# A change to a kernel

A Trainium2 kernel in raw Bass. Each change is traced through the code before it is run; then its result is given, and at the end why.

## The inputs

From the reference program:

~~~python
kernel_name = 'mk_macaron_d1_jaxref_r8_57b42b'
~~~

The reference program's inputs, by name, type and shape:

~~~text
L0_attn_x: float32 [32, 256, 128]
L0_attn_W_qk: float32 [128, 256]
L0_attn_b_qk: float32 [256]
L0_attn_W_v: float32 [128, 256]
L0_attn_b_v: float32 [256]
L0_attn_W_g: float32 [128, 256]
L0_attn_b_g: float32 [256]
L0_attn_W_o: float32 [256, 128]
L0_attn_b_o: float32 [128]
L0_ffn_Wfc_s: float32 [128, 512]
L0_ffn_bfc_s: float32 [512]
L0_ffn_Wproj_s: float32 [512, 128]
L0_ffn_bproj_s: float32 [128]
L0_ffn_Wr: float32 [128, 8]
L0_ffn_Wfc: float32 [8, 128, 512]
L0_ffn_bfc: float32 [8, 512]
L0_ffn_Wproj: float32 [8, 512, 128]
L0_ffn_bproj: float32 [8, 128]
~~~

## The kernel

This version passes the check below. Parts that the changes do not touch are left out, as marked.

~~~python
import math
from contextlib import ExitStack
import numpy as np
import concourse.bass as bass
from concourse import mybir
F32 = mybir.dt.float32
F32R = mybir.dt.float32r
U32 = mybir.dt.uint32
I32 = mybir.dt.int32
ALU = mybir.AluOpType
ACT = mybir.ActivationFunctionType
AX = mybir.AxisListType
ds = bass.ds
P = 128
SEQ = 256
TB = SEQ // P
HEADS, KD, VD = 16, 8, 16
VB = HEADS * VD
HID = 512
NE = 8
EX = NE + 1
JOB = 512
SUB = JOB // P
CH = HID // P
TOKENS = 32 * SEQ
SEQS = TOKENS // SEQ
BLOCKS = TOKENS // P
HALF = BLOCKS // 2
TILES = TOKENS // JOB
GRAIN = JOB // 2
MOST = TOKENS // 2 // GRAIN
PAIR_JOBS = NE // 2
HALF_JOBS = -(-(TOKENS // GRAIN + NE - 1) // 2)
ENTRIES = HALF_JOBS + PAIR_JOBS
JOBS = 2 * HALF_JOBS
LN_EPS = 1e-5
RMS_EPS = float(np.finfo(np.float32).eps)
DENOM_LO, DENOM_HI = 1.0, 50000.0
UP_RING, G_RING = 3, 8
PAIRS = HEADS // 2
QUADS, A_RING = HEADS // 4, 2
ROUTE, PLACE = 12, 42
HALF_TILES = TILES // 2
UP_SETS, STAGES = 3, 3
TURN_AT, SPLIT_AT = (3, 1), 4
COUNT_AT, PLACE_AT = (14, 5), (16, 7)
ROUTING_STEPS = ({12: 7, 13: 6, 15: 1, 17: 12, 18: 12, 19: 12}, {3: 5, 4: 8, 6: 1, 8: 18, 9: 18})
SHARED_FIRST = (TILES, 8)
BESIDE = (HALF_TILES, TILES - 2)
RESTORED = (14, 15, 8, 9, 10, 11, 12, 13)
LATE_SEQS, LATE_BY = 28, 4
LATE_COUNT, LATE_PLACE, LATE_SCATTER = 21, 22, 24
LATE_EACH = 4
LATE_FIRST = LATE_EACH * (SEQS - LATE_SCATTER)
LATE_STEPS = {**{(20, p): 2 for p in range(6)}, (20, 6): 1, (21, 6): 1, (22, 2): 1, (22, 6): 2, (22, 7): 4, (23, 0): 4, (23, 1): 4,
              (23, 2): 4, (23, 3): 3, (23, 4): 3, (23, 5): 2, (23, 6): 2, (23, 7): 3}
CAUSAL = 3 * P
ROW = 2 * HID
UP_ROW, UP_STRIDE = ROW + CH, ROW + 16
C_ID, C_BEFORE, C_IOTA = 0, P, 2 * P
C_LOWER = C_IOTA + NE
C_FULL = C_LOWER + NE * NE
C_EVEN = C_FULL + MOST
C_ENTRY = C_EVEN + PAIR_JOBS
C_END = C_ENTRY + 2 * ENTRIES
def job_order():
    shared = [("shared", t) for t in range(TILES)]
    pairs, whole = ([[("routed", HALF_JOBS * half + k) for k in ks] for half in range(2)]
                    for ks in (range(PAIR_JOBS), range(PAIR_JOBS, HALF_JOBS)))
# ... lines 70 to 75 left out
    for layer in range(2):
# ... lines 77 to 90 left out
def set_users(jobs):
    return {s: (job, i) for job in jobs for i, s in enumerate(job["sets"])}
def down_schedule(jobs):
    users, slots, last = set_users(jobs), {}, -1
    for s, (job, i) in sorted(users.items()):
        free = users[s - 2][0]["n"] + 2 if s >= 2 else 0
        at = min(max(job["n"], free, last + (i > 0)), job["n"] + 1)
        assert at >= free
        slots.setdefault(at, []).append(s)
        last = at
    return slots
def ffn_programs(nc, m):
    keep, pb, sem = m["keep"], m["bank"], m["sem"]
    stats = [keep(f"stats{i}", [P, SUB, 6]) for i in range(2)]
    mv = [keep(f"mv{i}", [P, SUB, 2]) for i in range(2)]
    veps, rstd = keep("veps", [P, SUB]), [keep(f"rstd{i}", [P, SUB]) for i in range(2)]
    shifted = [keep(f"shifted{i}", [P, SUB]) for i in range(2)]
    logits = keep("logits", [P, HALF, NE])
    gap, egap1 = keep("gap", [P, BLOCKS]), keep("egap1", [P, BLOCKS])
# ... lines 110 to 136 left out
    before = const[:, C_BEFORE:C_BEFORE + P]
    def xn_rows(n):
        return (m["xn_early"] if n < HALF else xn_late)[:, n % HALF, :]
    def up_parts(s):
        return w_up[s % UP_SETS][:, 0:HID], w_up[s % UP_SETS][:, HID:ROW]
# ... lines 142 to 163 left out
    cleared, stored, preset = [sem(f"cleared{i}") for i in range(2)], sem("stored"), sem("preset")
    shift_done = sem("shift_done")
    stats_step, var_eps, rstd_done, xn_done = sem("stats_step"), sem("var_eps"), sem("rstd_done"), sem("xn_done")
    xn_turned, xf_done, logits_done = sem("xn_turned"), sem("xf_done"), sem("logits_done")
    route, gap_done, egap_done, gate_step = sem("route"), sem("gap_done"), sem("egap_done"), sem("gate_step")
# ... lines 169 to 180 left out
    STATS = 2 * SUB
    counted_here = {"updates": 0, "combined": 0}
    def rows_of(dram, job):
        at = SUB * (job["k"] % HALF_JOBS)
        return dram[job["half"]][:, at:at + SUB, :]
    def nth_beside(layer, t):
        return t if layer == 0 else TILES + t - BESIDE[1]
    def wait_for_rows(engine, layer, t):
        if layer == 0:
            engine.wait_ge(xn_done, SUB * (t + 1))
        elif t < HALF_TILES:
            engine.wait_ge(late_xn, SUB * (t + 1))
        else:
            engine.wait_ge(xn_done, SUB * (TILES + RESTORED.index(t) + 1))
    def banks_of(q):
        return banks[q == 2]
    def up_weights_at(s):
        return 16 * (s // UP_SETS + 1)
    def gathers(layer, half):
        first = BLOCKS * (2 * layer + half)
        return range(first, first + BLOCKS)
    def block_and_choice(k):
        return k // BLOCKS % 2 * HALF + k % BLOCKS // 2, k % 2
    def sync_const(sp):
        sp.dma_start(const[:], m["const_dram"]).then_inc(loaded_const, 16)
# ... lines 206 to 229 left out
    def sync_save(sp, e):
        sp.wait_ge(w_lo_done, e + 1)
        sp.dma_start(m["up_rows"][:, e, 0:ROW], up_out[e % 2][:].rearrange("p i n -> p (i n)").bitcast(F32)).then_inc(up_saved[e % 2], 16)
    def sync_weights(sp, e):
        if e >= STAGES:
            sp.wait_ge(w_lo_done, e - STAGES + 1)
        up, down = m["w_dram"][e]
        sp.dma_start(stage[e % STAGES][:, 0:HID], up).then_inc(loaded_w[e % STAGES], 16)
        sp.dma_start(stage[e % STAGES][:, HID:].rearrange("p (c n) -> p c n", c=CH), down).then_inc(loaded_w[e % STAGES], 16)
    def sync_clear(sp, half):
        if half == 0:
            sp.wait_ge(preset, 2)
        for t in range(HALF_JOBS):
            sp.dma_start(m["x_slots"][half][:, SUB * t:SUB * (t + 1), :], y_rows[:]).then_inc(cleared[half], 16)
    def load_job(sp, job):
        ordinal = job["ordinal"]
        if ordinal >= 2:
            sp.wait_ge(x_turned, routed_jobs[ordinal - 2]["n"] + 1)
        sp.wait_ge(scattered[job["half"]], 16 * BLOCKS * (job["layer"] + 1))
        sp.dma_start(xj[ordinal % 2][:], rows_of(m["x_slots"], job)).then_inc(x_loaded[ordinal % 2], 16)
    def place_up(sp, job):
        sp.wait_ge(table_done, 2 * job["layer"] + job["half"] + 1)
        for at, s in enumerate(job["sets"]):
            e = sp.value_load(table[0:1, job["entry"] + at:job["entry"] + at + 1], min_val=1, max_val=NE)
            if s >= UP_SETS:
                sp.wait_ge(gelu_done, CH * (users[s - UP_SETS][0]["n"] + 1))
            sp.dma_start(w_up[s % UP_SETS][:].bitcast(F32), m["up_rows"][:, ds(e, 1), 0:UP_ROW].squeeze(1)).then_inc(up_ready[s % UP_SETS], 16)
    def sync_jobs(sp, layer):
        for job in of_layer[layer]:
            if job["routed"] and job["k"] % HALF_JOBS == 0:
                place_up(sp, job)
                load_job(sp, job)
            elif job["routed"]:
                load_job(sp, job)
                place_up(sp, job)
    def sync_store(sp, half):
        for t in range(half * TILES // 2, (half + 1) * TILES // 2):
            sp.wait_ge(combined, gathers(1, half)[0] + 2 * SUB * (t - half * TILES // 2 + 1))
            sp.wait_ge(x_updated, TILES + t + 1)
            sp.dma_start(m["out_dram"][:, SUB * t:SUB * (t + 1), :], x[:, SUB * t:SUB * (t + 1), :]).then_inc(stored, 16)
    def sync_end(sp):
        sp.wait_ge(stored, 16 * TILES)
        for half in range(2):
            sp.wait_ge(cleared[half], 16 * HALF_JOBS)
        sp.wait_ge(y_stored, 16 * 2 * JOBS)
    def turn_rows(pe, layer, t):
        at = nth_beside(layer, t)
        wait_for_rows(pe, layer, t)
        in_head = t < HALF_TILES
# ... lines 279 to 287 left out
    def score_rows(pe, layer, t):
        pe.wait_ge(xf_done, nth_beside(layer, t) + 1)
        if layer == 0 and t == HALF_TILES:
            pe.wait_ge(route, ROUTE + 3)
        for j in range(SUB):
            cols = slice((SUB * (t % HALF_TILES) + j) * NE, (SUB * (t % HALF_TILES) + j + 1) * NE)
            last = pe.matmul(logits_ps[:, cols], xf[t % 2 if t < HALF_TILES else 1][:, j * P:(j + 1) * P], wr[:], start=True, stop=True)
        last.then_inc(logits_done, 1)
    def count_rows(pe, q):
        pe.wait_ge(loaded_const, 16)
        pe.wait_ge(route, PLACE * q + ROUTE)
        for e in range(NE):
            last = pe.matmul(banks_of(q)["counts"][:, e:e + 1], chosen[:, e, :], ones[:, 0:1], start=True, stop=True)
        last.then_inc(counted, 1)
    def total_rows(pe, q):
        pe.wait_ge(route, PLACE * q + ROUTE + 2)
        pe.matmul(banks_of(q)["total"], ones[0:BLOCKS, :], counts[0:BLOCKS, :], start=True, stop=True).then_inc(totalled, 1)
    def place_rows(pe, q):
        position = banks_of(q)["position"]
        pe.wait_ge(route, PLACE * q + ROUTE + 2)
        pe.matmul(position, before, chosen.rearrange("p e c -> p (e c)"), start=True, stop=False)
        pe.matmul(position, ones[0:BLOCKS, :], ahead.rearrange("p e c -> p (e c)"), start=False, stop=True).then_inc(placed, 1)
    def tensor_route(pe):
        pe.wait_ge(loaded_small, 48)
        for t in range(HALF_TILES):
            turn_rows(pe, 0, t)
            if t:
                score_rows(pe, 0, t - 1)
        score_rows(pe, 0, HALF_TILES - 1)
        count_rows(pe, 0)
        total_rows(pe, 0)
        place_rows(pe, 0)
    def tensor_between(pe, layer, i):
        t = BESIDE[layer] + i - TURN_AT[layer]
        if BESIDE[layer] <= t - 1 < TILES:
            score_rows(pe, layer, t - 1)
        if BESIDE[layer] <= t < TILES:
            turn_rows(pe, layer, t)
        if i == COUNT_AT[layer]:
            count_rows(pe, 2 * layer + 1)
        if i == PLACE_AT[layer]:
            total_rows(pe, 2 * layer + 1)
            place_rows(pe, 2 * layer + 1)
    def late_seq(b):
        return b - LATE_BY if 0 <= b - LATE_BY < LATE_SEQS else None
    def late_rows(s, j):
        return xn_rows(TB * s + j) if s < SEQS // 2 else ring[:, TB * (s % 2) + j, :]
    def late_turn(pe, b):
        s = late_seq(b)
        if s is None:
            return
        pe.wait_ge(late_xn, TB * (s + 1))
        for j in range(TB):
            last = pe.transpose(late_ps[:, j * P:(j + 1) * P], late_rows(s, j), ident)
        last.then_inc(late_turned, 1)
# ... lines 343 to 354 left out
    def late_place(pe, b):
        place_rows(pe, 2)
    def late_cleared(pe, b):
        if late_seq(b) is not None:
            pe.wait_ge(late_taken, late_seq(b) + 1)
        if b == LATE_COUNT:
            pe.wait_ge(route, PLACE * 2 + ROUTE + 2)
        if b == LATE_PLACE:
            pe.wait_ge(route, PLACE * 2 + ROUTE + 3)
    def late_placed(pe, b):
        if b == LATE_PLACE:
            pe.wait_ge(position_taken, 1)
    def shares(job):
        return [slice(i * GRAIN, (i + 1) * GRAIN) for i in range(2)] if job["pair"] else [slice(0, JOB)]
    def tensor_jobs(pe, layer):
        def turn(job):
            if job["routed"]:
                pe.wait_ge(x_loaded[job["ordinal"] % 2], 16 * (job["ordinal"] // 2 + 1))
            else:
                wait_for_rows(pe, layer, job["k"])
            for j in range(SUB):
                rows = xj[job["ordinal"] % 2][:, j, :] if job["routed"] else xn_rows(SUB * job["k"] + j)
                last = pe.transpose(t_ps[:, j * P:(j + 1) * P], rows, ident)
            last.then_inc(x_turned, 1)
# ... lines 379 to 414 left out
        def back(job):
            pe.wait_ge(y_taken, job["n"] + 1)
            if not job["first"]:
                earlier = jobs[job["n"] - 1]
                pe.wait_ge(rows_done if earlier["routed"] else x_updated, earlier["ordinal"] + 1)
            for j in range(SUB):
                last = pe.transpose(b_ps[:, j * P:(j + 1) * P], y_sb[:, j * P:(j + 1) * P], ident)
            last.then_inc(y_turned, 1)
# ... lines 423 to 425 left out
        else:
            pe.wait_ge(m["ret_updated"], SEQS)
        turn(mine[0])
        for i, job in enumerate(mine):
# ... lines 430 to 440 left out
    def take_turned(act, layer, t):
        at = nth_beside(layer, t)
        act.wait_ge(xn_turned, at + 1)
        in_head = t < HALF_TILES
        back = 2 if in_head else 1
        if at >= back:
            act.wait_ge(logits_done, at - back + 1)
        act.activation(xf[t % 2 if in_head else 1][:], t_ps if in_head and t % 2 == 0 else turn_ps, ACT.Copy).then_inc(xf_done, 1)
    def round_weights(act, e):
        act.wait_ge(loaded_w[e % STAGES], 32 * (e // STAGES + 1))
        if e > 2:
            act.wait_ge(up_saved[e % 2], 16 * ((e - 1) // 2))
        act.activation((up_out[e % 2] if e else up_shared)[:, 0, :], stage[e % STAGES][:, 0:HID], ACT.Copy)
        act.activation(down_hi[:, e, :], stage[e % STAGES][:, HID:], ACT.Copy).then_inc(w_hi_done, 1)
    def scalar_route(act):
        act.wait_ge(loaded_small, 48)
        for t in range(HALF_TILES):
            take_turned(act, 0, t)
            if t == 3:
                round_weights(act, 0)
    def late_take(act, b):
        s = late_seq(b)
        if s is None:
            return
        act.wait_ge(late_turned, s + 1)
        if s:
            act.wait_ge(late_scored, s)
        act.activation(xf_late[:], late_ps[:, 0:TB * P], ACT.Copy).then_inc(late_xf, 1)
    def restore_rows(act, t):
        act.wait_ge(shift_late, 1)
        for j in range(SUB):
            n = SUB * t + j
            act.activation(xn_rows(n), x[:, n, :], ACT.Identity, bias=shifted_late[:, n - HALF:n - HALF + 1],
                           scale=rstd_late[:, n:n + 1]).then_inc(xn_done, 1)
    def scalar_between(act, layer, i):
        t = RESTORED[i] if layer == 1 and i < len(RESTORED) else BESIDE[0] + i - 2 if layer == 0 else TILES
        if layer == 1 and HALF_TILES <= t < BESIDE[1]:
            restore_rows(act, t)
        elif BESIDE[layer] <= t < TILES:
            act.wait_ge(shift_done, HALF_TILES + t - BESIDE[1] + 1 if layer else t - HALF_TILES + 1)
            for j in range(SUB):
                act.activation(xn_rows(SUB * t + j), x[:, SUB * t + j, :], ACT.Identity, bias=shifted[t % 2][:, j:j + 1],
                               scale=rstd[t % 2][:, j:j + 1]).then_inc(xn_done, 1)
        t = BESIDE[layer] + i - TURN_AT[layer] - 1
        if BESIDE[layer] <= t < TILES:
            take_turned(act, layer, t)
        if layer == 0 and 1 <= i - SPLIT_AT < EX:
            round_weights(act, i - SPLIT_AT)
    def scalar_jobs(act, layer):
        def take_x(job):
            n = job["n"]
            act.wait_ge(x_turned, n + 1)
            if n:
                act.wait_ge(up_done, CH * n)
            act.activation(x_hi[:], t_ps, ACT.Copy).then_inc(x_hi_done, 1)
# ... lines 496 to 522 left out
        def take_y(job):
            n = job["n"]
            act.wait_ge(down_half, 2 * n + 2)
            if job["routed"]:
                act.wait_ge(down_ready, job["sets"][-1] + 1)
            if not job["first"]:
                act.wait_ge(y_turned, n)
            bias = [bias_down[s % 2][:] for s in job["sets"]] or [biases[:, 0, CH:CH + 1]]
            for cols, added in zip(shares(job), bias):
                last = act.activation(y_sb[:, cols], y_ps[:, cols], ACT.Identity, bias=added)
            last.then_inc(y_taken, 1)
        def take_rows(job):
            act.wait_ge(y_turned, job["n"] + 1)
            if job["ordinal"]:
                act.wait_ge(y_stored, 16 * job["ordinal"])
            else:
                for half in range(2):
                    act.wait_ge(cleared[half], 16 * HALF_JOBS)
            act.activation(y_rows[:].rearrange("p j c -> p (j c)"), b_ps, ACT.Copy).then_inc(rows_done, 1)
            act.wait_ge(rows_done, job["ordinal"] + 1)
            act.dma_start(rows_of(m["y_slots"], job), y_rows[:]).then_inc(y_stored, 16)
        mine = of_layer[layer]
        take_x(mine[0])
        for i, job in enumerate(mine):
            if i >= 2:
                take_y(mine[i - 2])
            hidden(job)
            if i + 1 < len(mine):
                take_x(mine[i + 1])
            if i >= 2 and mine[i - 2]["routed"]:
                take_rows(mine[i - 2])
            scalar_between(act, layer, i)
        take_y(mine[-2])
        for s in down_slots.get(mine[-1]["n"] + 1, ()):
            if users[s][0]["layer"] == layer:
                place_down(s)
        if mine[-2]["routed"]:
            take_rows(mine[-2])
        take_y(mine[-1])
        if mine[-1]["routed"]:
            take_rows(mine[-1])
    def vector_preset(dve):
        dve.memset(half_neg[:], -0.5)
        dve.memset(eps[:], LN_EPS)
        dve.memset(euler[:], float(np.e))
        dve.memset(y_rows[:], 0.0).then_inc(preset, 2)
        dve.wait_ge(loaded_small, 48)
    chosen = big[:, 0:JOB].rearrange("p (e c) -> p e c", e=NE)
    ahead = big[0:BLOCKS, JOB:2 * JOB].rearrange("p (e c) -> p e c", e=NE)
    def row_stats(dve, layer, t):
        at = nth_beside(layer, t)
        if layer == 0:
            dve.wait_ge(loaded_x[0 if t < 2 else 1 if t < HALF_TILES else 2], 16)
        if at >= 2:
            dve.wait_ge(rstd_done, at - 1)
        for j in range(SUB):
            dve.bn_stats(stats[t % 2][:, j, :], x[:, SUB * t + j, :]).then_inc(stats_step, 1)
        dve.wait_ge(stats_step, STATS * at + SUB)
        for j in range(SUB):
            dve.bn_aggr(mv[t % 2][:, j, :], stats[t % 2][:, j, :]).then_inc(stats_step, 1)
    def split_weights(dve, e):
        dve.wait_ge(w_hi_done, e + 1)
        up = up_out[e % 2] if e else up_shared
        dve.tensor_tensor(up[:, 1, :], stage[e % STAGES][:, 0:HID], up[:, 0, :].bitcast(F32), ALU.subtract)
        dve.tensor_tensor(down_lo[:, e, :], stage[e % STAGES][:, HID:], down_hi[:, e, :].bitcast(F32), ALU.subtract).then_inc(w_lo_done, 1)
    def vector_between(dve, layer, i, routing):
        t = BESIDE[layer] + i + layer
        if t < TILES:
            row_stats(dve, layer, t)
        t = BESIDE[layer] + i - (1 - layer)
        if BESIDE[layer] <= t < TILES:
            dve.wait_ge(rstd_done, nth_beside(layer, t) + 1)
            if t >= BESIDE[layer] + 2:
                dve.wait_ge(xn_done, SUB * (t - 1))
            dve.scalar_tensor_tensor(shifted[t % 2][:], mv[t % 2][:, :, 0], -1.0, rstd[t % 2][:], ALU.mult, ALU.mult)\
               .then_inc(shift_done, 1)
        if layer == 0 and 2 <= i - SPLIT_AT < EX + 1:
            split_weights(dve, i - SPLIT_AT - 1)
        for _ in range(ROUTING_STEPS[layer].get(i, 0)):
            next(routing, None)
    def choose_and_place(dve, q):
        layer, half = q // 2, q % 2
        base = PLACE * q
        equal, key = (big[:, 2 * JOB + i * HALF * NE:2 * JOB + (i + 1) * HALF * NE].rearrange("p (n e) -> p n e", e=NE) for i in range(2))
        slot_part = big[:, 2 * JOB:3 * JOB].rearrange("p (e c) -> p e c", e=NE)
        beyond = big[:, JOB:2 * JOB].rearrange("p (e c) -> p e c", e=NE)
        passed = big[:, 3 * JOB:3 * JOB + NE * MOST].rearrange("p (n m) -> p n m", m=MOST)
        ended = big[:, 3 * JOB + NE * MOST:3 * JOB + NE * MOST + 2 * ENTRIES * NE].rearrange("p (j w e) -> p j w e", w=2, e=NE)
        wide = [P, HALF, NE]
        iota = const[:, C_IOTA:C_IOTA + NE].unsqueeze(1).to_broadcast(wide)
        if half:
            dve.wait_ge(slots_done, q)
        elif layer == 0:
            dve.memset(ones[:], 1.0)
            dve.wait_ge(loaded_const, 16)
        if layer == 0:
            dve.wait_ge(logits_done, HALF_TILES * (half + 1))
            dve.tensor_copy(logits[:].rearrange("p n e -> p (n e)"), logits_ps).then_inc(route, 1)
        elif half == 0:
            dve.wait_ge(late_taken, SEQS // 2)
            dve.tensor_copy(logits[:], logits_late[:, 0:HALF, :]).then_inc(route, 1)
        else:
            known = TB * LATE_SEQS - HALF
            dve.wait_ge(late_taken, LATE_SEQS)
            dve.tensor_copy(logits[:, 0:known, :], logits_late[:, HALF:TB * LATE_SEQS, :])
            dve.wait_ge(logits_done, nth_beside(1, TILES))
            dve.tensor_copy(logits[:, known:HALF, :].rearrange("p n e -> p (n e)"), logits_ps[:, known * NE:HALF * NE]).then_inc(route, 1)
        yield
        for k in range(2):
            one_hot = chosen.rearrange("p e (k n) -> p k n e", k=2)[:, k]
            dve.wait_ge(route, base + 6 * k + 1)
            dve.tensor_reduce(best[k][:], logits[:], AX.X, ALU.max).then_inc(route, 1)
            yield
            dve.wait_ge(route, base + 6 * k + 2)
            dve.tensor_tensor(equal, logits[:], best[k][:].unsqueeze(2).to_broadcast(wide), ALU.is_equal).then_inc(route, 1)
            yield
            dve.wait_ge(route, base + 6 * k + 3)
            dve.tensor_tensor(key, equal, iota, ALU.mult).then_inc(route, 1)
            yield
            dve.wait_ge(route, base + 6 * k + 4)
            dve.tensor_reduce(number[:], key, AX.X, ALU.min).then_inc(route, 1)
            yield
            dve.wait_ge(route, base + 6 * k + 5)
            dve.tensor_tensor(one_hot, number[:].unsqueeze(2).to_broadcast(wide), iota, ALU.is_equal).then_inc(route, 1)
            yield
            if k == 0:
                dve.wait_ge(route, base + 6)
                dve.scalar_tensor_tensor(logits[:], one_hot, -1e30, logits[:], ALU.mult, ALU.add).then_inc(route, 1)
                yield
        dve.tensor_tensor(gap[:, half * HALF:(half + 1) * HALF], best[1][:], best[0][:], ALU.subtract).then_inc(gap_done, 1)
        yield
        base += ROUTE
        dve.wait_ge(counted, q + 1)
        counts_at, total_at, position = (banks_of(q)[n] for n in ("counts", "total", "position"))
        dve.tensor_copy(counts[0:BLOCKS, :], counts_at).then_inc(route, 1)
        spread = [BLOCKS, NE, BLOCKS]
        dve.tensor_tensor(ahead, counts_at.unsqueeze(2).to_broadcast(spread), before[0:BLOCKS, 0:BLOCKS].unsqueeze(1).to_broadcast(spread),
                          ALU.mult).then_inc(route, 1)
        yield
        if q == 2:
# ... lines 663 to 682 left out
        for w in range(2):
            dve.tensor_tensor(pairs[:, w], parts_of[:, w].unsqueeze(1).to_broadcast([P, NE, NE]), lower, ALU.mult).then_inc(route, 1)
            yield
        dve.wait_ge(route, base + 8)
# ... lines 687 to 712 left out
        dve.wait_ge(route, base + 17)
        dve.tensor_scalar(over[:], expert[:], float(NE), -float(NE), ALU.is_ge, ALU.mult).then_inc(route, 1)
        yield
        dve.wait_ge(route, base + 18)
# ... lines 717 to 723 left out
        yield
        dve.tensor_scalar(first_slot[:], start[:, 1], float(JOB), None, ALU.mult).then_inc(route, 1)
        yield
        dve.tensor_scalar(whole_slots[:], parts_of[:, 1], float(JOB), None, ALU.mult).then_inc(route, 1)
        yield
        dve.wait_ge(route, base + 22)
        dve.scalar_tensor_tensor(shift[:], start[:, 0], float(GRAIN), whole_slots[:], ALU.mult, ALU.subtract).then_inc(route, 1)
        yield
        dve.wait_ge(route, base + 23)
# ... lines 733 to 743 left out
        dve.tensor_tensor(slot_part, position, first_slot[:].unsqueeze(2).to_broadcast(by_column), ALU.add).then_inc(route, 1)
        yield
        dve.wait_ge(route, base + 26)
        dve.tensor_tensor(beyond, beyond, shift[:].unsqueeze(2).to_broadcast(by_column), ALU.mult).then_inc(route, 1)
        yield
        dve.wait_ge(route, base + 27)
        dve.tensor_tensor(slot_part, slot_part, beyond, ALU.add).then_inc(route, 1)
        yield
        dve.wait_ge(route, base + 28)
        dve.tensor_tensor(slot_part, slot_part, chosen, ALU.mult).then_inc(route, 1)
        yield
        dve.wait_ge(route, base + 29)
        dve.tensor_reduce(slot_f[:], slot_part.rearrange("p e c -> p c e"), AX.X, ALU.add).then_inc(route, 1)
        yield
        dve.wait_ge(route, base + 30)
        dve.tensor_copy(slot[:, half * BLOCKS:(half + 1) * BLOCKS], slot_f[:]).then_inc(slots_done, 1)
    def vector_route(dve):
        for t in range(HALF_TILES):
            row_stats(dve, 0, t)
            if t:
                normalise(dve, t - 1)
            if t == 5:
                split_weights(dve, 0)
        normalise(dve, HALF_TILES - 1)
        for _ in choose_and_place(dve, 0):
            pass
    late_routing = {}
    def late_vector(dve, b, p):
        s = late_seq(b)
        if p == 1 and s is not None:
            dve.wait_ge(late_rstd, s + 1)
            if s >= SEQS // 2 + 2:
                dve.wait_ge(late_turned, s - 1)
            for j in range(TB):
                n = TB * s + j
                dve.tensor_scalar(late_rows(s, j), x[:, n, :], mv_late[:, n, 0:1], rstd_late[:, n:n + 1],
                                  ALU.subtract, ALU.mult).then_inc(late_xn, 1)
        if p == 6 and s is not None:
            dve.wait_ge(late_scored, s + 1)
            dve.tensor_copy(logits_late[:, TB * s:TB * s + TB, :].rearrange("p n e -> p (n e)"), late_ps[:, TB * P:TB * P + TB * NE])\
               .then_inc(late_taken, 1)
        s = late_seq(b + 1)
        if p == 6 and s is not None:
            dve.wait_ge(m["ret_updated"], s + 1)
            for j in range(TB):
                dve.bn_stats(stats_late[:, j, :], x[:, TB * s + j, :]).then_inc(late_stats, 1)
            dve.wait_ge(late_stats, 2 * TB * s + TB)
            for j in range(TB):
                dve.bn_aggr(mv_late[:, TB * s + j, :], stats_late[:, j, :]).then_inc(late_stats, 1)
        if (b, p) in LATE_STEPS:
            routing = late_routing.setdefault(2, choose_and_place(dve, 2))
            for _ in range(LATE_STEPS[b, p]):
                next(routing, None)
    def late_stats_of(dve, b):
        if b == SEQS - 2:
            row_stats(dve, 1, BESIDE[1])
    def vector_resume(dve):
        known = TB * LATE_SEQS - HALF
        dve.scalar_tensor_tensor(shifted_late[:, 0:known], mv_late[:, HALF:TB * LATE_SEQS, 0], -1.0, rstd_late[:, HALF:TB * LATE_SEQS],
                                 ALU.mult, ALU.mult).then_inc(shift_late, 1)
    def normalise(dve, t):
        dve.wait_ge(rstd_done, t + 1)
        for j in range(SUB):
            dve.tensor_scalar(xn_rows(SUB * t + j), x[:, SUB * t + j, :], mv[t % 2][:, j, 0:1], rstd[t % 2][:, j:j + 1],
                              ALU.subtract, ALU.mult).then_inc(xn_done, 1)
    def vector_gates(dve, q):
        rows = slice(q % 2 * HALF, (q % 2 + 1) * HALF)
        dve.wait_ge(egap_done, q + 1)
        dve.tensor_scalar(egap1[:, rows], egap[:, rows], 2.0, 2.0, ALU.mult, ALU.add).then_inc(gate_step, 1)
        dve.wait_ge(gate_step, 3 * q + 1)
        dve.reciprocal(gate[:, 0, rows], egap1[:, rows]).then_inc(gate_step, 1)
        dve.wait_ge(gate_step, 3 * q + 2)
        dve.tensor_tensor(gate[:, 1, rows], gate[:, 0, rows], egap[:, rows], ALU.mult).then_inc(gate_step, 1)
        dve.wait_ge(gate_step, 3 * q + 3)
    def combine(dve, k):
        n, choice = block_and_choice(k)
        dve.wait_ge(gathered[k % G_RING], 16 * (k // G_RING + 1))
        dve.wait_ge(x_updated, counted_here["updates"])
        if choice:
            dve.wait_ge(combined, k)
        dve.scalar_tensor_tensor(x[:, n, :], ring[:, k % G_RING, :], gate[:, choice, n:n + 1], x[:, n, :],
                                 ALU.mult, ALU.add).then_inc(combined, 1)
        counted_here["combined"] = k + 1
    def vector_jobs(dve, layer, meanwhile):
        def split_x(job):
            n = job["n"]
            dve.wait_ge(x_hi_done, n + 1)
            dve.tensor_tensor(x_lo[:], t_ps, x_hi[:].bitcast(F32), ALU.subtract).then_inc(x_lo_done, 1)
        def split_h(job, s):
            n = job["n"]
            buf = h[2 * (n % 2) + s]
            dve.wait_ge(gelu_done, CH * n + 2 * s + 2)
            if n:
                dve.wait_ge(down_half, 2 * n - 1 + s)
            dve.tensor_copy(h_hi[s][:], buf[:]).then_inc(hi_done, 1)
            dve.wait_ge(hi_done, 2 * n + s + 1)
            dve.tensor_tensor(h_lo[s][:], buf[:], h_hi[s][:].bitcast(F32), ALU.subtract).then_inc(lo_done, 1)
        def update(job):
            t = job["k"]
            dve.wait_ge(y_turned, job["n"] + 1)
            if counted_here["combined"]:
                dve.wait_ge(combined, counted_here["combined"])
            rows = x[:, SUB * t:SUB * (t + 1), :].rearrange("p j c -> p (j c)")
            dve.scalar_tensor_tensor(rows, b_ps, 0.5, rows, ALU.mult, ALU.add).then_inc(x_updated, 1)
            counted_here["updates"] += 1
        mine, routing = of_layer[layer], choose_and_place(dve, 2 * layer + 1)
        split_x(mine[0])
        for i, job in enumerate(mine):
            if i + 1 < len(mine):
                split_x(mine[i + 1])
            if i >= 2 and not mine[i - 2]["routed"]:
                update(mine[i - 2])
            split_h(job, 0)
            split_h(job, 1)
            vector_between(dve, layer, i, routing)
            meanwhile(i)
        for job in mine[-2:]:
            if not job["routed"]:
                update(job)
    def row_scale(pool, layer, t):
        at = nth_beside(layer, t)
        pool.wait_ge(stats_step, STATS * (at + 1))
        if at:
            pool.wait_ge(rstd_done, at)
        pool.tensor_tensor(veps[:], mv[t % 2][:, :, 1], eps[:], ALU.add).then_inc(var_eps, 1)
        pool.wait_ge(var_eps, at + 1)
        if at >= 2:
            pool.wait_ge(xn_done, SUB * (at - 1))
        pool.tensor_tensor(rstd[t % 2][:], veps[:], half_neg[:], ALU.pow).then_inc(rstd_done, 1)
    def pool_route(pool):
        pool.wait_ge(preset, 1)
        for t in range(HALF_TILES):
            row_scale(pool, 0, t)
    def slots_of(half, k):
        col = half * BLOCKS + (k % 2) * HALF + k // 2
        return bass.IndirectOffsetOnAxis(ap=slot[:, col:col + 1], axis=0)
    def scatter_rows(pool, q, ks):
        layer, half = q // 2, q % 2
        if ks[0] == 0:
            pool.wait_ge(slots_done, q + 1)
            if q == 2:
                pool.wait_ge(late_xn, HALF)
            else:
                pool.wait_ge(xn_done, SUB * (TILES * layer + HALF_TILES * (1 if layer else half + 1)))
            if layer == 0:
                pool.wait_ge(cleared[half], 16 * HALF_JOBS)
        for k in ks:
            if q == 0 and k % 5 == 3 and k // 5 < HALF_TILES:
                row_scale(pool, layer, HALF_TILES + k // 5)
            if q == 2 and k in (LATE_FIRST, LATE_FIRST + 4):
                row_scale(pool, layer, BESIDE[1] + (k > LATE_FIRST))
            pool.indirect_dma_start(m["x_slot_rows"][half], slots_of(half, k), xn_rows(half * HALF + k // 2), None)\
                .then_inc(scattered[half], 16)
    def pool_scatter(pool, q, ks=range(BLOCKS)):
        scatter_rows(pool, q, ks)
        rows = slice(q % 2 * HALF, (q % 2 + 1) * HALF)
        pool.wait_ge(gap_done, q + 1)
        pool.tensor_tensor(egap[:, rows], euler[:, rows], gap[:, rows], ALU.pow).then_inc(egap_done, 1)
    def late_pool(pool, b, place):
        s = late_seq(b + 1)
        if b >= LATE_SCATTER and place:
            at = LATE_EACH * (b - LATE_SCATTER) + (place - 1) * LATE_EACH // 2
            scatter_rows(pool, 2, range(at, at + LATE_EACH // 2))
        if place == 2 and s is not None:
            pool.wait_ge(late_stats, 2 * TB * (s + 1))
            pool.tensor_tensor(veps_late[:], mv_late[:, TB * s:TB * s + TB, 1], eps[:, 0:TB], ALU.add).then_inc(late_var, 1)
            pool.wait_ge(late_var, s + 1)
            pool.tensor_tensor(rstd_late[:, TB * s:TB * s + TB], veps_late[:], half_neg[:, 0:TB], ALU.pow).then_inc(late_rstd, 1)
    def pool_gather(pool, k):
        layer, half = k // (2 * BLOCKS), k // BLOCKS % 2
        pool.wait_ge(y_stored, 16 * (JOBS * layer + HALF_JOBS * (half + 1)))
        if k >= G_RING:
            pool.wait_ge(combined, k - G_RING + 1)
        pool.indirect_dma_start(ring[:, k % G_RING, :], None, m["y_slot_rows"][half], slots_of(half, k % BLOCKS))\
            .then_inc(gathered[k % G_RING], 16)
# ... lines 919 to 925 left out
def retention_programs(nc, m, late):
    sb, pb = m["placed"]("ret", m["region"]), m["bank"]
    def sem(n):
        return m["sem"]("ret_" + n)
    seqs = SEQS
    x, ident = m["x"], m["ident"][:]
    mask = sb("mask", [P, 2 * P])
# ... lines 933 to 955 left out
    stats = sb("stats", [P, TB, 6])
    mv = sb("mv", [P, TB, 2])
    veps = sb("veps", [P, TB])
    rstd = sb("rstd", [P, TB])
    qk = [sb(f"qk{i}", [P, QUADS, 2, SEQ], F32R) for i in range(2)]
    gates = [sb(f"gates{i}", [P, TB, VB]) for i in range(2)]
# ... lines 962 to 972 left out
    split_hi, split_lo, preset = sem("split_hi"), sem("split_lo"), sem("preset")
    stats_step, var_eps, rstd_done, xn_done = sem("stats_step"), sem("var_eps"), sem("rstd_done"), sem("xn_done")
    bias_added = sem("bias_added")
    xn_turned, x_hi_done, x_lo_done = sem("xn_turned"), sem("x_hi_done"), sem("x_lo_done")
# ... lines 977 to 984 left out
    norm_step, root_done, r_gated, norm_applied = sem("norm_step"), sem("root_done"), sem("r_gated"), sem("norm_applied")
    gated_turned, gated_t_done, out_done, x_updated = sem("gated_turned"), sem("gated_t_done"), sem("out_done"), m["ret_updated"]
    jobs_over = 16 * JOBS
    STATS, NORM = 2 * TB, 4
    def first(b):
        return b == 0
    def after(b, n):
        return b > n
    def before_end(b, n):
        return b < seqs - n
    def sync_load(sp):
        for dst, src in ((w_qk[:], m["w_qk_dram"]), (w_vg, m["w_vg_dram"]), (bqk[:], m["b_qk_dram"]),
                         (decay[:].rearrange("p k t -> p (k t)"), m["decay_dram"]),
                         (bvg[:], m["b_vg_dram"].partition_broadcast(P)), (mask[:], m["mask_dram"]),
                         (wo[:], m["w_o_dram"]), (bo[:], m["b_o_dram"].partition_broadcast(P))):
            sp.dma_start(dst, src).then_inc(loaded, 16)
# ... lines 1001 to 1015 left out
    def tensor(pe):
        def turn(b):
            pe.wait_ge(xn_done, TB * (b + 1))
            if isinstance(b, int) and b == 1:
                pe.wait_ge(g_done, 1)
            elif not first(b):
                pe.wait_ge(g_done, b - 1)
            for j in range(TB):
                last = pe.transpose(p_ps[:, 0, j * P:(j + 1) * P], xn[:, j, :], ident)
            last.then_inc(xn_turned, 1)
        def project_qk(b, par):
            pe.wait_ge(x_lo_done, b + 1)
            for k in range(2):
                cols = slice(k * P, (k + 1) * P)
                pe.matmul(p_ps[:, k, :], wqk_hi[:, cols], x_hi[par][:], start=True, stop=False)
                pe.matmul(p_ps[:, k, :], wqk_hi[:, cols], x_lo[par][:], start=False, stop=False)
                last = pe.matmul(p_ps[:, k, :], wqk_lo[:, cols], x_hi[par][:], start=False, stop=True)
            last.then_inc(qk_projected, 1)
        def project_rows(par, cols, done):
            for j in range(TB):
                hi, lo = (part[par][:, j * P:(j + 1) * P] for part in (x_hi, x_lo))
                pe.matmul(p_ps[:, j, :], hi, wvg_hi[:, cols], start=True, stop=False)
                pe.matmul(p_ps[:, j, :], hi, wvg_lo[:, cols], start=False, stop=False)
                last = pe.matmul(p_ps[:, j, :], lo, wvg_hi[:, cols], start=False, stop=True)
            last.then_inc(done, 1)
        def project_v(b, par):
            if first(b):
                pe.wait_ge(f_done, 1)
            elif before_end(b, 1):
                pe.wait_ge(f_done, b + 2)
            else:
                pe.wait_ge(g_done, b)
            project_rows(par, slice(0, VB), v_projected)
        def project_g(b, par):
            pe.wait_ge(v_done, b + 1)
            project_rows(par, slice(VB, 2 * VB), g_projected)
# ... lines 1052 to 1096 left out
        def turn_r(b):
            pe.wait_ge(r_evicted, b + 1)
            if after(b, 1):
                pe.wait_ge(x_updated, b - 1)
            for j in range(TB):
                for k in range(VB // P):
                    last = pe.transpose(t_ps[:, j * VB + k * P:j * VB + (k + 1) * P],
                                        r_turned[:, k * SEQ + j * P:k * SEQ + (j + 1) * P], ident)
            last.then_inc(r_back, 1)
        def turn_sums(b):
            pe.wait_ge(sums_taken, b + 1)
            pe.wait_ge(square_done, b + 1)
            for j in range(TB):
                last = pe.transpose(t_ps[:, j * P:(j + 1) * P], sums[:, j * P:(j + 1) * P], ident)
            last.then_inc(sums_turned, 1)
# ... lines 1112 to 1122 left out
        def project_out(b):
            pe.wait_ge(gated_t_done, b + 1)
            late["late_placed"](pe, b + 3)
            for j in range(TB):
                for k in range(VB // P):
                    last = pe.matmul(t_ps[:, j * P:(j + 1) * P], gated_t[:, k * SEQ + j * P:k * SEQ + (j + 1) * P],
                                     wo[:, k, :], start=(k == 0), stop=(k == VB // P - 1))
            last.then_inc(out_done, 1)
# ... lines 1131 to 1200 left out
    def scalar_prepare(act):
        act.wait_ge(loaded, 128)
        act.activation(wqk_hi[:], w_qk[:], ACT.Copy).then_inc(split_hi, 1)
        act.activation(wvg_hi[:], w_vg, ACT.Copy).then_inc(split_hi, 1)
    def scalar(act):
        def take_x(b, par):
            act.wait_ge(xn_turned, b + 1)
            act.activation(x_hi[par][:], p_ps[:, 0, :], ACT.Copy).then_inc(x_hi_done, 1)
        def round_qk(b):
            act.wait_ge(f_done, b + 1)
            if not first(b):
                act.wait_ge(qk_spread, 64 * b)
            act.activation(parts[:, :, 0, :], f[:], ACT.Copy).then_inc(hi_done, 1)
        def take_off(b, p):
            act.wait_ge(mask_done, PAIRS * b + p + 1)
            heads = slice(2 * (p % 2), 2 * (p % 2) + 2)
            act.activation(masked[p // 2][:, heads, 2 * P:3 * P], s_ps[:, p % 2, :, 3 * P:4 * P], ACT.Copy).then_inc(off_done, 1)
        def magnitudes(b, q):
            act.wait_ge(off_done, PAIRS * b + 2 * q + 2)
            if not first(b) or q >= A_RING:
                act.wait_ge(summed, QUADS * b + q - A_RING + 1)
            act.activation(absed[q % A_RING][:], masked[q][:], ACT.Abs).then_inc(abs_done, 1)
        def evict_r(b):
            act.wait_ge(mixed, 2 * (b + 1))
            if not first(b):
                act.wait_ge(r_back, b)
            act.activation(r_turned[:], r_ps, ACT.Copy).then_inc(r_evicted, 1)
        def take_r(b, par):
            act.wait_ge(r_back, b + 1)
            if after(b, 1):
                act.wait_ge(gated_turned, b - 1)
            act.activation(r_sb[par][:], t_ps, ACT.Copy).then_inc(r_taken, 1)
            if after(b, 1):
                act.wait_ge(out_done, b - 1)
            act.activation(square[:], t_ps, ACT.Square).then_inc(square_done, 1)
        def take_sums(b):
            act.wait_ge(summed, QUADS * (b + 1))
            if not first(b):
                act.wait_ge(sums_turned, b)
            act.activation(sums[:], a_ps[:, 0:SEQ], ACT.Copy).then_inc(sums_taken, 1)
        def take_gated(b):
            act.wait_ge(gated_turned, b + 1)
            if before_end(b, 1):
                act.wait_ge(norm_step, NORM * (b + 1) + 3)
            act.activation(gated_t[:], t_ps, ACT.Copy).then_inc(gated_t_done, 1)
# ... lines 1246 to 1296 left out
    def vector(dve, meanwhile):
        def prep_stats(b):
            if not first(b):
                dve.wait_ge(rstd_done, b)
                dve.wait_ge(xn_done, TB * b)
            for j in range(TB):
                dve.bn_stats(stats[:, j, :], x[:, ds(TB * b + j, 1), :].squeeze(1)).then_inc(stats_step, 1)
            dve.wait_ge(stats_step, STATS * b + TB)
            dve.memset(carrier[:], 0.0)
            for j in range(TB):
                dve.bn_aggr(mv[:, j, :], stats[:, j, :]).then_inc(stats_step, 1)
        def prep_normalise(b):
            dve.wait_ge(rstd_done, b + 1)
            dve.wait_ge(stats_step, STATS * (b + 1))
            if not first(b):
                dve.wait_ge(xn_turned, b)
            for j in range(TB):
                dve.tensor_scalar(xn[:, j, :], x[:, ds(TB * b + j, 1), :].squeeze(1), mv[:, j, 0:1],
                                  rstd[:, j:j + 1], ALU.subtract, ALU.mult).then_inc(xn_done, 1)
        def split_x(b, par):
            dve.wait_ge(x_hi_done, b + 1)
            dve.tensor_tensor(x_lo[par][:], p_ps[:, 0, :], x_hi[par][:].bitcast(F32), ALU.subtract).then_inc(x_lo_done, 1)
        def fold_decay(b):
            dve.wait_ge(qk_projected, b + 1)
            if not first(b):
                dve.wait_ge(lo_done, b)
            for k in range(2):
                last = dve.scalar_tensor_tensor(f[:, k, :], p_ps[:, k, :], bqk[:, k:k + 1], decay[:, k, :], ALU.add, ALU.mult)
            last.then_inc(f_done, 1)
        def split_qk(b):
            dve.wait_ge(hi_done, b + 1)
            dve.tensor_tensor(parts[:, :, 1, :], f[:], parts[:, :, 0, :].bitcast(F32), ALU.subtract).then_inc(lo_done, 1)
        def take_v(b, par):
            dve.wait_ge(v_projected, b + 1)
            if after(b, 1):
                dve.wait_ge(mixed, 2 * (b - 1))
            pairs = "p (q i d) -> p q i d"
            for j in range(TB):
                last = dve.tensor_tensor(v[par][:, j, :, 0:3:2, :], p_ps[:, j, :].rearrange(pairs, q=PAIRS, i=2),
                                         bvg[:, 0:VB].rearrange(pairs, q=PAIRS, i=2), ALU.add)
            last.then_inc(v_done, 1)
        def take_g(b, par):
            dve.wait_ge(g_projected, b + 1)
            if after(b, 1):
                dve.wait_ge(r_gated, b - 1)
            dve.tensor_tensor(gates[par][:], p_ps, bvg[:, VB:2 * VB].unsqueeze(1).to_broadcast([P, TB, VB]), ALU.add)\
               .then_inc(g_done, 1)
        def apply_mask(b, p):
            dve.wait_ge(scored, PAIRS * b + p + 1)
            if not first(b):
                dve.wait_ge(mixed, 2 * (b - 1) + p // 4 + 1)
                dve.wait_ge(abs_done, QUADS * (b - 1) + p // 2 + 1)
            heads = slice(2 * (p % 2), 2 * (p % 2) + 2)
            dve.tensor_tensor(masked[p // 2][:, heads, 0:2 * P], s_ps[:, p % 2, :, P:3 * P],
                              mask[:].unsqueeze(1).to_broadcast([P, 2, 2 * P]), ALU.mult).then_inc(mask_done, 1)
        def norm_denominator(b):
            base = NORM * b
            dve.wait_ge(sums_turned, b + 1)
            if not first(b):
                dve.wait_ge(norm_step, base)
            taken = t_ps[:, 0:SEQ].rearrange("p (j i k) -> p j i k", j=TB, k=32)[:, :, :, 0:QUADS]
            dve.tensor_scalar(denom[:].rearrange("p (j k i) -> p j i k", j=TB, i=4), taken, DENOM_LO, DENOM_HI,
                              ALU.max, ALU.min).then_inc(norm_step, 1)
            dve.wait_ge(norm_step, base + 1)
            dve.scalar_tensor_tensor(denom[:], denom[:], RMS_EPS, denom[:], ALU.mult, ALU.mult).then_inc(norm_step, 1)
        def norm_power(b):
            base = NORM * b
            dve.wait_ge(norm_step, base + 2)
            dve.wait_ge(square_done, b + 1)
            if not first(b):
                dve.wait_ge(norm_applied, b)
            dve.tensor_reduce(ssum[:], square[:].rearrange("p (h d) -> p h d", d=VD), AX.X, ALU.add).then_inc(norm_step, 1)
            dve.wait_ge(norm_step, base + 3)
            dve.scalar_tensor_tensor(ssum[:], ssum[:], 1.0 / VD, denom[:], ALU.mult, ALU.add).then_inc(norm_step, 1)
        def norm_apply(b, par):
            wide = r_sb[par][:].rearrange("p (h d) -> p h d", d=VD)
            dve.wait_ge(r_gated, b + 1)
            dve.wait_ge(root_done, b + 1)
            dve.tensor_tensor(wide, wide, ssum[:].unsqueeze(2).to_broadcast([P, TB * HEADS, VD]), ALU.mult)\
               .then_inc(norm_applied, 1)
        def update(b):
            dve.wait_ge(out_done, b + 1)
            dve.wait_ge(bias_added, b + 1)
            rows = x[:, ds(TB * b, TB), :].rearrange("p j c -> p (j c)")
            dve.tensor_tensor(rows, t_ps[:, 0:SEQ], rows, ALU.add).then_inc(x_updated, 1)
# ... lines 1382 to 1433 left out
    def gpsimd(pool, meanwhile):
        def prep_rstd(b):
            pool.wait_ge(stats_step, STATS * (b + 1))
            if not first(b):
                pool.wait_ge(xn_done, TB * b)
            pool.tensor_tensor(veps[:], mv[:, :, 1], eps[:], ALU.add).then_inc(var_eps, 1)
            pool.wait_ge(var_eps, b + 1)
            pool.tensor_tensor(rstd[:], veps[:], half_neg[:], ALU.pow).then_inc(rstd_done, 1)
        def add_bias(b):
            pool.wait_ge(xn_done, TB * (b + 1))
            rows = x[:, ds(TB * b, TB), :]
            pool.tensor_tensor(rows, rows, bo[:].unsqueeze(1).to_broadcast([P, TB, P]), ALU.add).then_inc(bias_added, 1)
        def apply_gates(b, par):
            pool.wait_ge(r_taken, b + 1)
            pool.wait_ge(g_done, b + 1)
            flat = r_sb[par][:].rearrange("p (j c) -> p j c", j=TB)
            pool.tensor_tensor(flat, flat, gates[par][:], ALU.mult).then_inc(r_gated, 1)
        def root(b):
            pool.wait_ge(norm_step, NORM * (b + 1))
            pool.tensor_tensor(ssum[:], ssum[:], power[:], ALU.pow).then_inc(root_done, 1)
# ... lines 1454 to 1480 left out
def build(nc, x, const, mask, decay, w_qk, b_qk, w_vg, b_vg, w_o, b_o, wfc_s, wproj_s, wr, wfc, wproj, biases,
          x_slots, y_slots, up_rows, qk_copies, out):
    ctx = ExitStack()
    with ctx:
        def sb(n, shape, dt=F32):
            return ctx.enter_context(nc.sbuf_tensor(n, shape, dt))
        def sem(n):
            return ctx.enter_context(nc.semaphore(n))
        psum = ctx.enter_context(nc.psum_tensor("psum", [P, 8, 512], F32))
        def bank(k, count=1):
            return psum[:, k:k + count, :].rearrange("p k c -> p (k c)")
        def placed(prefix, start):
            at = [start]
            def allocate(n, shape, dt=F32):
                t = nc.alloc_sbuf_tensor_at(f"{prefix}_{n}", shape, dt, offset=at[0])
                at[0] += -(-4 * math.prod(shape[1:]) // 32) * 32
                assert at[0] <= nc.sbuf_top, (prefix, n, at[0], nc.sbuf_top)
                return t
            return allocate
        m = {
            "sem": sem, "bank": bank, "placed": placed, "ret_updated": sem("ret_x_updated"),
            "y_stored": sem("y_stored"), "gathered": [sem(f"gathered{i}") for i in range(G_RING)],
            "x": sb("x", [P, BLOCKS, P]),
# ... lines 1504 to 1525 left out
        def spread(ks, i, start, each):
            return ks[max(0, (i - start) * each):max(0, (i - start + 1) * each)]
        @block.sync
        def _(sp):
            ffn["sync_load"](sp)
            ffn["sync_jobs"](sp, 0)
            ret["sync_load"](sp)
            ret["sync"](sp)
            sp.wait_ge(ret["x_updated"], SEQS)
            ffn["sync_jobs"](sp, 1)
            ffn["sync_store"](sp, 0)
            ffn["sync_store"](sp, 1)
            ffn["sync_end"](sp)
        @block.tensor
        def _(pe):
            ffn["tensor_route"](pe)
            ffn["tensor_jobs"](pe, 0)
            ret["tensor"](pe)
            ffn["tensor_jobs"](pe, 1)
        @block.scalar
        def _(act):
            ffn["scalar_route"](act)
            ffn["scalar_jobs"](act, 0)
            ret["scalar_prepare"](act)
            ret["scalar"](act)
            ffn["scalar_jobs"](act, 1)
# ... lines 1552 to 1556 left out
                def meanwhile(i):
                    if i == first_gather:
                        ffn["vector_gates"](dve, 2 * layer)
                        ffn["vector_gates"](dve, 2 * layer + 1)
                    for k in spread(gathers(layer, 0), i, first_gather, 4):
                        ffn["combine"](dve, k)
                    if layer == 1:
                        for k in spread(gathers(1, 1), i, last_gather, 4):
                            ffn["combine"](dve, k)
                            remaining.remove(k)
                return meanwhile
            def in_retention(b, p):
                for k in spread(gathers(0, 1), 2 * b + p - 1, 0, 2) if p in (1, 2) else ():
                    ffn["combine"](dve, k)
                ffn["late_vector"](dve, b, p)
# ... lines 1572 to 1583 left out
            def in_retention(b, place):
                for k in gathers(0, 1)[4 * (b + 1) + place:4 * (b + 1) + (4 if place == 2 else place + 1)]:
                    ffn["pool_gather"](pool, k)
                ffn["late_pool"](pool, b, place)
# ... lines 1588 to 1600 left out
def causal_mask():
    tri = np.triu(np.ones((P, P)))
    return np.concatenate([tri, tri], axis=1).astype(np.float32)
def decay_factors():
    gamma = (1.0 - 2.0 ** (-5.0 - np.arange(HEADS)))[:, None]
    at = np.arange(SEQ)[None, :]
    scale = np.sqrt((1.0 - gamma ** (at + 1)) / (1.0 - gamma))
    both = np.stack([gamma ** (at - P) / scale, gamma ** (P - at)], axis=1)
    return np.repeat(both, KD, axis=0).reshape(P, 2 * SEQ).astype(np.float32)
# ... lines 1610 to 1623 left out
def kernel(L0_attn_x, L0_attn_W_qk, L0_attn_b_qk, L0_attn_W_v, L0_attn_b_v, L0_attn_W_g, L0_attn_b_g,
# ... lines 1625 to 1651 left out
    for name, a in arrays.items():
        a = np.ascontiguousarray(a)
        feeds[f"in_{name}"] = a
        args.append(nc.dram_tensor(f"in_{name}", a.shape, mybir.dt.from_np(a.dtype), kind="ExternalInput").ap())
    for name in ("x_slots", "y_slots"):
        args.append([nc.dram_tensor(f"{name}{half}", (HALF_JOBS * JOB, P), F32).ap() for half in range(2)])
    args.append(nc.dram_tensor("up_rows", (EX * P, UP_STRIDE), F32).ap())
    args.append(nc.dram_tensor("qk_copies", (4 * P, 2 * SEQ), F32).ap())
    args.append(nc.dram_tensor("out", feeds["in_x"].shape, F32, kind="ExternalOutput").ap())
# ... lines 1661 to 1664 left out
~~~

## The check

Each version is built for the chip and then run in the instruction-level simulator with its race detector on. The run must end, and the outputs must be finite and agree with the reference within bounds. A version can fail by a data race, a semaphore race, a deadlock, NaN or inf, wrong values, a read of memory that it has not written, or a refusal by the build. The simulator fills memory that was never written with NaN and refuses most reads of bytes that still belong to an earlier tile.

## Change 1, to the kernel above

~~~diff
--- before.py
+++ after.py
@@ -585,17 +585,19 @@
         up = up_out[e % 2] if e else up_shared
         dve.tensor_tensor(up[:, 1, :], stage[e % STAGES][:, 0:HID], up[:, 0, :].bitcast(F32), ALU.subtract)
         dve.tensor_tensor(down_lo[:, e, :], stage[e % STAGES][:, HID:], down_hi[:, e, :].bitcast(F32), ALU.subtract).then_inc(w_lo_done, 1)
+    def shift_rows(dve, layer, t):
+        dve.wait_ge(rstd_done, nth_beside(layer, t) + 1)
+        if t >= BESIDE[layer] + 2:
+            dve.wait_ge(xn_done, SUB * (t - 1))
+        dve.scalar_tensor_tensor(shifted[t % 2][:], mv[t % 2][:, :, 0], -1.0, rstd[t % 2][:], ALU.mult, ALU.mult)\
+           .then_inc(shift_done, 1)
     def vector_between(dve, layer, i, routing):
-        t = BESIDE[layer] + i + layer
-        if t < TILES:
+        t = BESIDE[layer] + i
+        if layer == 0 and t < TILES:
             row_stats(dve, layer, t)
-        t = BESIDE[layer] + i - (1 - layer)
-        if BESIDE[layer] <= t < TILES:
-            dve.wait_ge(rstd_done, nth_beside(layer, t) + 1)
-            if t >= BESIDE[layer] + 2:
-                dve.wait_ge(xn_done, SUB * (t - 1))
-            dve.scalar_tensor_tensor(shifted[t % 2][:], mv[t % 2][:, :, 0], -1.0, rstd[t % 2][:], ALU.mult, ALU.mult)\
-               .then_inc(shift_done, 1)
+        t = BESIDE[layer] + i - 1
+        if layer == 0 and BESIDE[layer] <= t < TILES:
+            shift_rows(dve, layer, t)
         if layer == 0 and 2 <= i - SPLIT_AT < EX + 1:
             split_weights(dve, i - SPLIT_AT - 1)
         for _ in range(ROUTING_STEPS[layer].get(i, 0)):
@@ -801,6 +803,9 @@
         known = TB * LATE_SEQS - HALF
         dve.scalar_tensor_tensor(shifted_late[:, 0:known], mv_late[:, HALF:TB * LATE_SEQS, 0], -1.0, rstd_late[:, HALF:TB * LATE_SEQS],
                                  ALU.mult, ALU.mult).then_inc(shift_late, 1)
+        dve.wait_ge(m["ret_updated"], SEQS)
+        row_stats(dve, 1, BESIDE[1] + 1)
+        shift_rows(dve, 1, BESIDE[1])
     def normalise(dve, t):
         dve.wait_ge(rstd_done, t + 1)
         for j in range(SUB):
@@ -848,6 +853,8 @@
             counted_here["updates"] += 1
         mine, routing = of_layer[layer], choose_and_place(dve, 2 * layer + 1)
         split_x(mine[0])
+        if layer == 1:
+            shift_rows(dve, 1, BESIDE[1] + 1)
         for i, job in enumerate(mine):
             if i + 1 < len(mine):
                 split_x(mine[i + 1])
~~~

### Trace

1. The diff, hunk by hunk.
- Hunk 1 moves the shift computation into `shift_rows`. It touches `shifted`, `mv`, `rstd` and the semaphores `rstd_done`, `xn_done` and `shift_done`. `vector_between` now calls `row_stats` and `shift_rows` for layer 0 only.
- Hunk 2 makes `vector_resume` also wait for `ret_updated >= SEQS`, run `row_stats(dve, 1, 15)` and run `shift_rows(dve, 1, 14)`. It touches `x` rows 56 to 63 in effect, `stats[1]`, `mv[1]`, `mv[0]`, `rstd[0]` and `shifted[0]`.
- Hunk 3 makes `vector_jobs` run `shift_rows(dve, 1, 15)` after `split_x(mine[0])`. It touches `mv[1]`, `rstd[1]` and `shifted[1]`.
- No shape, allocation or PSUM bank changes.

2. Constants. TOKENS = 8192, so TILES = 16, HALF_TILES = 8, SEQS = 32, BESIDE = (8, 14), SUB = 4 and STATS = 8. `nth_beside(1, 14)` = 16 and `nth_beside(1, 15)` = 17.

3. Does layer 0 stay the same? Old: `t = BESIDE[layer] + i + layer` gives 8 + i, and `i - (1 - layer)` gives 8 + i - 1. New: 8 + i and 8 + i - 1. At i = 0 statistics run for tile 8 and no shift runs. At i = 4 they run for 12 and 11. At i = 8, t = 16 is skipped and tile 15 is shifted. The set and the order are identical, and the waits inside `shift_rows` are the old ones, including `xn_done >= SUB * (t - 1)` from t = 10.

4. Does layer 1 lose or double a call? Old layer 1: i = 0 ran `row_stats` for 15 and a shift for 14, and i = 1 ran a shift for 15. New: the `row_stats` for 15 and the shift for 14 sit in `vector_resume`, and the shift for 15 sits before the loop. `late_stats_of` at b = 30 still supplies the statistics for 14. Each is issued once. `shift_done` goes 8, 9, 10, and the ACT waits for tiles 14 and 15 are 8 + 0 + 1 = 9 and 8 + 1 + 1 = 10. The counts agree.

5. Does `row_stats(1, 15)` read finished rows? It reads `x` rows 60 to 63, sequences 30 and 31. The last writer is `update(31)`, which increments `x_updated`, the same semaphore as `m["ret_updated"]`, to 32. `add_bias` on GpSimd writes before it, and `update` waits for `bias_added >= b + 1`. The old place was covered indirectly through the PE wait on `ret_updated` and `x_hi_done`. The new place has its own `dve.wait_ge(m["ret_updated"], SEQS)`. The Trainium skill (VectorE) says that the DRAIN does not make a same-engine read after write safe, so that wait is needed, and it is present.

6. Counts inside it. `rstd_done >= 16` is met by sixteen layer 0 scales. These also finish the GpSimd reads of `mv[1]` for ordinal 15. `stats_step` stands at 16 * 8 + 8 = 136 after tile 14. Four `bn_stats` make 140, and the wait is 8 * 17 + 4 = 140. Four `bn_aggr` make 144. GpSimd waits for 136 for ordinal 16 and 144 for ordinal 17. Could tile 15's increments stand in for missing ones of tile 14? All of them are VectorE's own, and the Trainium skill calls that queue strict FIFO. 136 is tile 14's last `bn_aggr`. Retention uses the separate `ret_stats_step`.

7. Could overwriting `mv[1]` or `stats[1]` race? The previous readers of `mv[1]` are the GpSimd scale of ordinal 15 and the layer 0 shift of tile 15 on VectorE. That shift raised `shift_done` to 8, ACT consumed it to produce xn_done = 64, and the layer 1 pipeline is long past it. Tile 14 uses the parity 0 buffers, so the pending `row_scale` of tile 14 reads nothing that tile 15 writes.

8. `shift_rows(1, 14)` waits for `rstd_done >= 17`. The producer is `row_scale(pool, 1, 14)` at k == LATE_FIRST = 4 * (32 - 24) = 32. It needs stats_step 136, rstd_done 16 and xn_done 4 * 15 = 60, all available. `late_pool` covers scatters 0 to 31 for b = 24 to 31, so k = 32 falls after the loop. The scatter at ks[0] = 32 takes none of the opening waits. Nothing printed there needs a later VectorE instruction, so the earlier blocking wait closes no cycle.

9. Is `shifted[0]` free when it is written? Its last readers are ACT's tile 14 activations in layer 0, which bring `xn_done` to 60. `shift_rows` itself takes no `xn_done` wait because 14 < 16. However, GpSimd waited for `xn_done >= 60` before the `pow` that raises `rstd_done` to 17, and VectorE waits for 17. That chain orders the write, and it also carries `mv[0]` through stats_step 136.

10. `shift_rows(1, 15)` waits for `rstd_done >= 18`. GpSimd reaches it at k == 36, needing stats_step 144 (issued in `vector_resume`, earlier on VectorE), rstd_done 17 and xn_done 4 * 16 = 64. Layer 0 supplied exactly 64. No layer 1 `restore_rows` increment is required, so ACT waiting for `shift_done` 9 or 10 cannot close a loop. `shifted[1]` was last read by the activations ending at xn_done 64, which the same chain orders.

11. Does `split_x(mine[0])` before it depend on these shifts? It waits for `x_hi_done`. ACT's `take_x(mine[0])` precedes every `scalar_between`, and PE's `turn` waits for the load or for layer 1 rows. Part of `tensor_jobs` is left out. For a shared tile below 8 the wait is `late_xn`. The delay on VectorE before `split_x(mine[1])` holds up PE and ACT only until GpSimd passes k = 36, and GpSimd waits on none of them in the printed lines.

12. ACT may now write `xn_rows(56..59)` earlier, since shift_done 9 comes before VectorE's `split_h` of the first job. Could that meet retention data in aliased space? `shift_done` 9 is now issued after the wait for `ret_updated` 32, and that count is downstream of retention's last projections and update. ACT reaches the write only after `hidden(job)` of its own first job. The write of `xn_rows` does not reach a live retention value by any printed line. `stats`, `mv`, `rstd` and `shifted` come from `keep`, and the tile 14 statistics already use `stats` and `mv` during retention.

13. Could ACT's reads of `x` tiles 14 and 15, or the statistics, collide with `update`? The statistics moved earlier and still precede every layer 1 `update` on VectorE. ACT's restores keep their slots.

14. Where `vector_resume` is called is left out. Its new wait would hang if it ran before `update(31)` on VectorE. Its old body reads statistics for the late sequences, and its name and its pairing with `vector_jobs` fit a place after the retention part. No printed line contradicts that. Operands are the same shapes and engines as before, so nothing new is put to the build.

15. Weighing. Counts, parities and transitive orders all close. The riskiest new access is `bn_stats` on `x` rows 60 to 63 directly after retention, closed by `dve.wait_ge(m["ret_updated"], SEQS)`. The next is the early write of `shifted`, closed through `rstd_done` and the GpSimd wait on `xn_done`. The residual risk is a hang from the unseen call place or the unseen GpSimd order around k = 32. The forecast is a pass.

Verdict before the run: it passes the check (chance of passing: 88 in 100).

### Result

The version passed the check. It also gave the right result on a Trainium2 chip.

## Why change 1 passed

A near version failed with a data race:

~~~text
RaceCondition: Single-core race (core 0)
READ(x) without proper synchronization with prior op WRITE(x) which is DVE instruction #1866, but this READ is only synchronized with DVE instructions through #1865.
Prior Instruction I-24829 : DVE TensorTensor wait:S[ret_bias_added]>=32 out=[dt.float32@x_set+7936:[[8192, 128], [1, 256]]] in=[dt.float32@psum_set+3072:[[4096, 128], [1, 256]], dt.float32@x_set+7936:[[8192, 128], [1, 256]]] op=AluOpType.add  update:S[ret_x_updated]++1
Current Instruction I-24834 : DVE BNStats out=[dt.float32@stats1_set+12:[[24, 128], [1, 6]]] in=[dt.float32@x_set+7936:[[8192, 128], [1, 128]]]  update:S[stats_step]++1
~~~

From that version to this one:

~~~diff
--- before.py
+++ after.py
@@ -804,4 +804,5 @@
         dve.scalar_tensor_tensor(shifted_late[:, 0:known], mv_late[:, HALF:TB * LATE_SEQS, 0], -1.0, rstd_late[:, HALF:TB * LATE_SEQS],
                                  ALU.mult, ALU.mult).then_inc(shift_late, 1)
+        dve.wait_ge(m["ret_updated"], SEQS)
         row_stats(dve, 1, BESIDE[1] + 1)
         shift_rows(dve, 1, BESIDE[1])
~~~

The easiest place to break was the new `row_stats(dve, 1, BESIDE[1] + 1)` in `vector_resume`. It reads `x` blocks 60 to 63 directly after retention. The last retention update, b = 31, writes blocks 62 and 63 on the same engine with `.then_inc(x_updated, 1)`. The waits inside `row_stats` are `rstd_done` >= 16 and `stats_step` >= 140; the second comes only after the four `bn_stats`, so neither orders their reads after that update. `dve.wait_ge(m["ret_updated"], SEQS)` does: the 32nd increment is that update's own completion.

The near version lacks only this line. Its message names the pair: the TensorTensor that updates `ret_x_updated`, writing `x_set+7936` (7936 / 128 = block 62), against the BNStats into `stats1_set+12` (j = 2 of tile 15). The read was synchronized only through DVE #1865, while the write is #1866.

The rule is the Trainium skill's on VectorE: the DRAIN does not make a same-engine read after write safe. The message applies the same rule.

In the kernel before the change, these statistics ran in `vector_between` at i = 0. `split_x(mine[0])` had already waited for `x_hi_done`, which follows PE's `pe.wait_ge(m["ret_updated"], SEQS)` through `x_turned`. Moving the call ahead of `split_x` removed that cover.

The moved shifts are ordered by `rstd_done` 17 and 18, after Pool's waits for `xn_done` 60 and 64.

The trace in hindsight. The forecast was right. Step 5 decided it: it names `update(31)`, the indirect cover at the old place and the explicit wait at the new one, and cites the rule that the near version's race bears out.

Step 1 is false where it says hunk 2 touches "`x` rows 56 to 63 in effect". `row_stats(dve, 1, 15)` reads blocks 60 to 63, and the shift for tile 14 reads `mv[0]` and `rstd[0]`, not `x`.

Step 14 guessed the call place of `vector_resume`, which is left out, and step 11 rested partly on `tensor_jobs`. The pass settles the hang feared in step 14 and the Pool order doubt of step 15. The counts 16, 136, 140, 144, 17 and 18 recount correctly.

To carry over. When a Vector read is moved ahead of a wait that covered it through other engines, check that the new place itself waits for the completion of the last Vector write to those bytes, since program order on VectorE does not supply it.
